# A change to a kernel

A Trainium2 kernel in raw Bass. Each change is traced through the code before it is run; then its result is given, and at the end why.

## The inputs

The reference program's inputs, by name, type and shape:

~~~text
x: float32 [128, 64, 128]
adj: float32 [64, 64]
L0_gnn_W1: float32 [128, 128]
L0_gnn_b1: float32 [128]
L0_gnn_W2: float32 [128, 128]
L0_gnn_b2: float32 [128]
L0_ffn_Wg: float32 [128, 8]
L0_ffn_bg: float32 [8]
L0_ffn_W1: float32 [8, 128, 512]
L0_ffn_b1: float32 [8, 512]
L0_ffn_W2: float32 [8, 512, 128]
L0_ffn_b2: float32 [8, 128]
L1_gnn_Wg0: float32 [128, 128]
L1_gnn_bg0: float32 [128]
L1_gnn_Wg1: float32 [128, 128]
L1_gnn_bg1: float32 [128]
L1_gnn_Wih: float32 [4, 512, 128]
L1_gnn_Whh: float32 [4, 512, 128]
L1_gnn_bih: float32 [4, 512]
L1_gnn_bhh: float32 [4, 512]
L1_ffn_W1: float32 [128, 512]
L1_ffn_b1: float32 [512]
L1_ffn_Wg: float32 [512, 8]
L1_ffn_bg: float32 [8]
L1_ffn_Wd: float32 [8, 512, 128]
L1_ffn_bd: float32 [8, 128]
~~~

## The kernel

This version passes the check below. Parts that the changes do not touch are left out, as marked.

~~~python
from contextlib import ExitStack
import concourse.bass as bass
from concourse import mybir
F32 = mybir.dt.float32
I32 = mybir.dt.int32
BF16 = mybir.dt.bfloat16
ALU = mybir.AluOpType
ACT = mybir.ActivationFunctionType
AX = mybir.AxisListType
ds = bass.ds
P = 128
N = 64
D = 128
B = 128
TILES = B * N // P
GT = 4
GROUPS = TILES // GT
GC = GT * P
HID = 512
C = HID // P
E = 8
EPS = 1e-5
SKIPS = 4
GATES = 4
FETCHES = GT
PAIR = 2 * GT
SLOT_TILE = 2 * P
REGION = -(-((B * N + E * (P - 1)) // P) // 2) * 2
SLOTS0 = 2 * REGION * P
# ... lines 30 to 36 stand in the diff
HALF = N // 2
SECT = 64
# ... lines 39 to 43 left out
SEED = 1597463007.0
AHEAD = 14
TINY = 1e-30
NUDGE = 1e-15
HUGE = 1e12
STRETCH = 4.0
# ... lines 50 to 56 stand in the diff
    pass
class Chain:
    def __init__(self, eng, sem):
        self.eng, self.sem, self.n = eng, sem, 0
# ... lines 61 to 64 left out
    def put(self, ins):
        ins.then_inc(self.sem, 1)
        self.n += 1
        return self.n
    def need(self, n):
        if n:
            self.eng.wait_ge(self.sem, n)
    def reset(self):
        if self.n:
            self.eng.wait_ge(self.sem, self.n)
            self.eng.sem_inc(self.sem, -self.n)
        self.n = 0
def sweep(eng, step, last=GROUPS, tail=0):
# ... lines 78 to 88 left out
def spectrum(nc, k, sem, A, loads, x_tok):
    with ExitStack() as own:
        def sb(name, shape, dtype=F32):
            return own.enter_context(nc.sbuf_tensor("h_" + name, shape, dtype))
# ... lines 93 to 95 left out
        M = sb("M", [N, P])
# ... lines 97 to 99 left out
        half_B, root = sb("half_B", [P, N]), sb("root", [P, N])
        deg, scale, offd = sb("deg", [P, N]), sb("scale", [P, N]), sb("offd", [N, N])
# ... lines 102 to 112 left out
        both, upper_half, lower_half = (sb(n, [P, P], BF16) for n in ("both", "upper_half", "lower_half"))
        swap, below = sb("swap", [P, P]), sb("below", [P, P])
        diag2, coup2, need = sb("diag2", [P, HALF]), sb("coup2", [P, HALF]), sb("need", [P, N])
# ... lines 116 to 124 left out
        L0, U, LU, R = (sb(n, [N, N]) for n in ("L0", "U", "LU", "R"))
        UT2, E2 = sb("UT2", [N, P]), sb("E2", [N, P])
        rows, rows2 = sb("rows", [BIAS_ROWS, P]), sb("rows2", [SKIPS * GATES, P])
        ps, ident, ones, BDU, BDUT, BDAT = k.ps, k.ident, k.ones, k.BDU, k.BDUT, k.BDAT
# ... lines 129 to 138 left out
        ch, s_load = k.ch, k.s_load
        block = own.enter_context(nc.Block())
# ... lines 141 to 193 left out
            def normalized(g, tiles):
                if g >= 2:
                    pool.wait_ge(s_tokens, g - 1)
                for j in range(tiles):
                    n = g * GT + j
                    last = pool.tensor_scalar(k.ZB[g % 2][:, j * P:(j + 1) * P], k.X[:, n, :], k.mean[:, n:n + 1],
                                              k.rstd[:, n:n + 1], ALU.subtract, ALU.mult)
                last.then_inc(s_z, 1)
# ... lines 202 to 664 left out
        last = dve.bn_stats(k.st6[:, ds(g * GT + j, 1), :].rearrange("p a s -> p (a s)"),
                            k.X[:, ds(g * GT + j, 1), :].rearrange("p a d -> p (a d)"))
# ... lines 667 to 673 left out
    link(dve.scalar_tensor_tensor(out=k.va[:, :], in0=k.va[:, :], scalar=0.25, in1=k.vb[:, :],
                                  op0=ALU.mult, op1=ALU.add))
# ... lines 676 to 687 left out
def normalize(dve, k, g, u, s_z):
    for j in range(GT):
        last = dve.tensor_scalar(k.ZB[u][:, j * P:(j + 1) * P],
                                 k.X[:, ds(g * GT + j, 1), :].rearrange("p a d -> p (a d)"),
                                 k.mean[:, ds(g * GT + j, 1)], k.rstd[:, ds(g * GT + j, 1)],
                                 ALU.subtract, ALU.mult)
    last.then_inc(s_z, 1)
def group_of(buf, g):
    return buf[:, ds(g * GT, GT), :]
# ... lines 697 to 701 left out
    s_stats, mixed, h_ready, dn_done, o_ready, back_done, added = (
        sem("a_" + n) for n in "stats mixed h dn o back added".split())
    MIX, DN, BACK = k.ps[0:2], k.ps[2:4], k.ps[4:6]
# ... lines 705 to 707 left out
        block = own.enter_context(nc.Block())
# ... lines 709 to 730 left out
        def _(act):
            for g in range(GROUPS):
                u = g % 2
                act.wait_ge(mixed, g + 1)
                if g >= 2:
                    act.wait_ge(dn_done, g - 1)
                act.activation(HT[u][:, :], MIX[u][:, :], ACT.Relu, bias=k.b_g0up[:, :]).then_inc(h_ready, 1)
# ... lines 738 to 762 left out
def pick_first(dve, link, k, scores, tiles, out, m, t):
    link(dve.tensor_reduce(out=m, in_=scores, axis=AX.X, op=ALU.max))
    link(dve.tensor_tensor(t, scores, m[:, :, None].to_broadcast([P, tiles, E]), ALU.is_equal))
    link(dve.tensor_tensor(t, t, k.prio[:, None, :].to_broadcast([P, tiles, E]), ALU.mult))
    top = k.vb[:, 0:tiles]
    link(dve.tensor_reduce(out=top, in_=t, axis=AX.X, op=ALU.max))
    link(dve.tensor_tensor(out, t, top[:, :, None].to_broadcast([P, tiles, E]), ALU.is_equal))
def rows_of_tiles(dram):
    return dram.rearrange("(t p) d -> p t d", p=P)
def keep_normalized(sp, k, z, z_ready, kept):
    zt = rows_of_tiles(z)
    def step(g, u, r):
        if isinstance(g, int) and g == GROUPS:
            return
        sp.wait_ge(z_ready, g + 1)
        sp.dma_start(group_of(zt, g), k.ZB[u][:, :].rearrange("p (t d) -> p t d", d=D)).then_inc(kept[u], 16)
# ... lines 779 to 781 left out
def gate0(nc, k, sem, z):
    s_std, s_std_done = sem("b_std"), sem("b_std_done")
    z_ready, turned, turned_sb, logits, logits_sb, s_ex, s_exd = (
        sem("b_z"), sem("b_turned"), sem("b_turned_sb"), sem("b_logits"), sem("b_logits_sb"),
        sem("b_ex"), sem("b_exd"))
    kept = [sem(f"b_kept{u}") for u in range(2)]
    TR, GA = [k.ps[0], k.ps[1]], [k.ps[2], k.ps[3]]
    with ExitStack() as own:
        m1 = own.enter_context(nc.sbuf_tensor("b_m1", [P, TILES], F32))
        m2 = own.enter_context(nc.sbuf_tensor("b_m2", [P, TILES], F32))
        ex = own.enter_context(nc.sbuf_tensor("b_ex", [P, TILES], F32))
        tm = own.enter_context(nc.sbuf_tensor("b_tm", [P, TILES, E], F32))
        block = own.enter_context(nc.Block())
        @block.sync
        def _(sp):
            keep_normalized(sp, k, z, z_ready, kept)
# ... lines 798 to 829 left out
        def _(act):
            norm_root(act, k, s_std, s_std_done)
            def step(g, u, r):
                if isinstance(g, int) and g == GROUPS:
                    return
                act.wait_ge(turned, g + 1)
                if not (isinstance(g, int) and g < 2):
                    act.wait_ge(logits, g - 1)
                act.activation(k.ZS[u][:, :], TR[u][:, :], ACT.Copy).then_inc(turned_sb, 1)
            sweep(act, step)
            act.wait_ge(s_ex, 1)
            act.activation(ex[:, :], m2[:, :], ACT.Exp).then_inc(s_exd, 1)
        @block.tensor
        def _(pe):
            def step(g, u, r):
                first, end = isinstance(g, int) and g == 0, isinstance(g, int) and g == GROUPS
                v = 1 - u
                if not end:
                    pe.wait_ge(z_ready, g + 1)
                    if not (isinstance(g, int) and g < 2):
                        pe.wait_ge(turned_sb, g - 1)
# ... lines 851 to 853 left out
                    last.then_inc(turned, 1)
                if not first:
                    pe.wait_ge(turned_sb, g)
                    if not (isinstance(g, int) and g < 3):
                        pe.wait_ge(logits_sb, g - 2)
                    for j in range(GT):
                        last = pe.matmul(GA[v][:, j * E:(j + 1) * E], k.ZS[v][:, j * P:(j + 1) * P],
                                         k.w_gate0[:, :], start=True, stop=True)
# ... lines 862 to 910 stand in the diff
                got_both = link.put(tt_(both[:, :], ve, vo, ALU.add))
                got_mean = link.put(tt_(k.mean[:, r], me, mo, ALU.add))
                link.need(got_even)
                got_even = link.put(tt_(var[:, :], var[:, :], var[:, :], ALU.mult))
                link.need(got_both)
                link.put(ts_(both[:, :], both[:, :], 1.0 / D, EPS, ALU.mult, ALU.add))
                link.need(got_mean)
# ... lines 918 to 1142 stand in the diff
    choices = [k.K1, k.K2]
    n = len(choices)
    TOT, RANK, SEATS = k.ps[0:2], k.ps[2:4], k.ps[5]
    LIST = k.ps[4][0:REGION, 0:n * P]
    DEEP = 4
    with ExitStack() as own:
        def mine(name, shape, dtype=F32):
            return own.enter_context(nc.sbuf_tensor(f"r_{name}", shape, dtype))
        M = mine("M", [P, n, E, TILES], BF16)
        S, slot, prod = (mine(x, [P, n, E, TILES]) for x in ("S", "slot", "prod"))
        ones = mine("ones", [P, E * TILES])
        cnt, nb, end, off = (mine(x, [P, n, E]) for x in ("cnt", "nb", "end", "off"))
        blocks = mine("blocks", [P, n * E], I32)
        te, ef = mine("te", [1, n * REGION, E]), mine("ef", [1, n * REGION])
        pos, before_lo, hi = (mine(x, [P, n * TILES]) for x in ("pos", "before_lo", "hi"))
        low, high = (mine(x, [P, n * TILES], I32) for x in ("low", "high"))
        above = [mine(f"above{b}", [P, P]) for b in range(DEEP)]
        ohh = [mine(f"ohh{b}", [P, REGION]) for b in range(DEEP)]
        own_seats, summed = (mine(x, [REGION, n, P]) for x in ("own_seats", "summed"))
        zero, half_token = mine("zero", [P, REGION]), mine("half_token", [P, TILES])
        program = own.enter_context(nc.Block())
# ... lines 1164 to 1241 left out
        def _(act):
            act.wait_ge(placed, 1)
            with act.Fori(0, TILES * n // DEEP) as i:
                for b in range(DEEP):
                    t, c = i * (DEEP // n) + b // n, b % n
                    act.wait_ge(oh_used, i * DEEP + (b + 1))
                    act.activation(above[b][:, :], k.irow[:, 0:P], ACT.Sign,
                                   bias=before_lo[:, ds(t + c * TILES, 1)]).then_inc(ab_ready, 1)
# ... lines 1250 to 1275 left out
    staged, w_ready, b_ready, turned, turned_sb, up, gelu, dn, y_ready, used = (
        sem("c_" + n) for n in "staged w b turned turned_sb up gelu dn y used".split())
    HALVES = SLOT_TILE // P
# ... lines 1279 to 1282 left out
    TR, UP, Y = k.ps[0:2], [k.ps[2:4], k.ps[4:6]], k.ps[6:8]
    NT, PER = SLOTS0 // SLOT_TILE, C * HALVES
# ... lines 1285 to 1287 left out
        def mine(name, shape, count=2):
            return [own.enter_context(nc.sbuf_tensor(f"c_{name}{u}", shape, F32)) for u in range(count)]
        Z = [mine(f"Z{u}_", [P, P], HALVES) for u in range(2)]
        ZT, ys, H = mine("ZT", [P, SLOT_TILE]), mine("ys", [P, HALVES, D]), mine("H", [P, C, SLOT_TILE])
        w1, b1 = ([mine(f"{name}_{u}_", [P, width], HALVES) for u in range(2)] for name, width in (("w1", HID), ("b1", C)))
        rows = mine("rows", [P, D], Y_RING)
        block = own.enter_context(nc.Block())
# ... lines 1295 to 1299 left out
            def fetch(t, h):
                pool.indirect_dma_start(Z[t % 2][h][:, :], None, z,
                                        bass.IndirectOffsetOnAxis(ap=k.sitter[:, t * HALVES + h:t * HALVES + h + 1], axis=0)
                                        ).then_inc(z_in[t % 2][h], 16)
# ... lines 1304 to 1334 left out
        def _(sp):
            def step(t, u, r):
                if isinstance(t, int) and t == NT:
                    return
                sp.wait_ge(y_ready, t + 1)
                sp.dma_start(yt[:, ds(t * HALVES, HALVES), :], ys[u][:, :, :]).then_inc(stored[u], 16)
            sweep(sp, step, NT)
            for u in range(2):
                sp.wait_ge(stored[u], 16 * (NT // 2))
# ... lines 1344 to 1479 left out
def rounds(eng, step, tiles, first, last):
    for t in range(first):
        step(t, t % DEPTH, t // DEPTH)
    with eng.Fori(0, (tiles - first - last) // DEPTH) as i:
        for j in range(first, first + DEPTH):
            step(i * DEPTH + j, j % DEPTH, i + j // DEPTH)
    for t in range(tiles - last, tiles):
        step(t, t % DEPTH, t // DEPTH)
def experts_out(nc, k, sem, z, out):
    turned, turned_sb, up, gelu, dn, biased, y_ready = (
        sem("g_" + n) for n in "turned turned_sb up gelu dn biased y".split())
    fetched = [sem(f"g_fetched{b}") for b in range(DEPTH)]
    placed = [sem(f"g_placed{b}") for b in range(DEPTH)]
    TR, UP, Y = k.ps[0:2], [k.ps[2:4], k.ps[4:6]], k.ps[6:8]
    NT, HALVES = SLOTS1 // SLOT_TILE, SLOT_TILE // P
    with ExitStack() as own:
        def mine(name, shape, count):
            return [own.enter_context(nc.sbuf_tensor(f"g_{name}{u}", shape, F32)) for u in range(count)]
        Z = [mine(f"Z{b}_", [P, ROW], HALVES) for b in range(DEPTH)]
# ... lines 1499 to 1524 stand in the diff
        def _(dve):
            b2 = k.b_dn1[:, :, :].rearrange("p e d -> p (e d)")
            def step(t, b, r):
                es = [dve.value_load(k.expert[0:1, ds(t * HALVES + h, 1)], min_val=0, max_val=E - 1) for h in range(HALVES)]
                dve.wait_ge(dn, t + 1)
                if not (isinstance(t, int) and t < DEPTH):
                    dve.wait_ge(placed[b], r * (16 * HALVES))
                for h in range(HALVES):
                    dve.tensor_tensor(ys[b][h][:, :], Y[b % 2][:, h * D:(h + 1) * D], b2[:, ds(es[h] * D, D)], ALU.add
                                      ).then_inc(biased, 1)
                for h in range(HALVES):
                    dve.wait_ge(biased, t * HALVES + (h + 1))
                    last = dve.scalar_tensor_tensor(out=ys[b][h][:, :], in0=ys[b][h][:, :], scalar=Z[b][h][:, 2 * D:2 * D + 1],
                                                    in1=Z[b][h][:, D:2 * D], op0=ALU.mult, op1=ALU.add)
                last.then_inc(y_ready, 1)
            rounds(dve, step, NT, DEPTH, 0)
        @block.scalar
        def _(act):
            def turn_out(t, u):
                act.wait_ge(turned, t + 1)
                act.activation(ZT[u][:, :], TR[u][:, 0:SLOT_TILE], ACT.Copy).then_inc(turned_sb, 1)
# ... lines 1546 to 1600 left out
    for _ in range(3):
        link(dve.tensor_tensor(t, out, half, ALU.mult))
        link(dve.tensor_tensor(t, t, out, ALU.mult))
        link(dve.scalar_tensor_tensor(out=out, in0=t, scalar=1.5, in1=out, op0=ALU.add, op1=ALU.mult))
def gnn1(nc, k, sem, y):
    (scaled, z_ready, mixed, mixed_sb, up, h_ready, dn, o_ready, mix2, h2, used, fed, gated, cell, tanh_c, hid) = (
        sem("d_" + n) for n in
        "scaled z mixed mixed_sb up h dn o mix2 h2 used fed gated cell tanhc hid".split())
    fetched = [sem(f"d_fetched{b}") for b in range(AHEAD)]
    MIX, UP, DN, MIX2, GATE = [k.ps[0], k.ps[7]], k.ps[1], k.ps[2], k.ps[3], k.ps[4:7]
    USED = [0, 2, 3]
    with ExitStack() as own:
        def pair(name):
            return [own.enter_context(nc.sbuf_tensor(f"d_{name}{u}", [P, GC], F32)) for u in range(2)]
        Y = [own.enter_context(nc.sbuf_tensor(f"d_Y{b}", [P, D], F32)) for b in range(AHEAD)]
        O, HT, HS, gi, gg, go, cs, tcs = (pair(n) for n in "O H HS gi gg go cs tc".split())
        gates = {0: gi, 2: gg, 3: go}
        bits, half, root = (own.enter_context(nc.sbuf_tensor(f"d_{n}", [P, GT], F32)) for n in ("bits", "half", "root"))
        block = own.enter_context(nc.Block())
        @block.gpsimd
        def _(pool):
            for n in range(TILES):
                b = n % AHEAD
                if n >= AHEAD:
                    pool.wait_ge(used, n + 1 - AHEAD)
                pool.indirect_dma_start(Y[b][:, :], None, y,
                                        bass.IndirectOffsetOnAxis(ap=k.seat[1][:, n:n + 1], axis=0)
                                        ).then_inc(fetched[b], 16)
# ... lines 1629 to 1825 left out
def lstm(nc, k, sem):
    fed, gate, gated, cell, tanh_c, hid = (sem("e_" + n) for n in "fed gate gated cell tanhc hid".split())
    with ExitStack() as own:
# ... lines 1829 to 1833 left out
        block = own.enter_context(nc.Block())
# ... lines 1835 to 1896 left out
        def _(dve):
# ... lines 1898 to 1930 left out
            total = base + 2 * pairs * p
            dve.wait_ge(hid, total + 2)
def gnn_ffn_kernel(nc, x, adj, g0_W1, g0_b1, g0_W2, g0_b2, f0_Wg, f0_bg, f0_W1, f0_b1, f0_W2, f0_b2,
                   g1_W0, g1_b0, g1_W1, g1_b1, Wih, Whh, bih, bhh, f1_W1, f1_b1, f1_Wg, f1_bg, f1_Wd, f1_bd, out):
    x_tok = x.rearrange("b n d -> (b n) d").rearrange("(t p) d -> p t d", p=P)
    with ExitStack() as ctx:
        def sb(name, shape, dtype=F32):
            return ctx.enter_context(nc.sbuf_tensor(name, shape, dtype))
        def sem(name):
            return ctx.enter_context(nc.semaphore(name))
        ps = [ctx.enter_context(nc.psum_tensor(f"ps{i}", [P, GC], F32)) for i in range(8)]
        X = sb("X", [P, TILES, D])
        BIG = sb("BIG", [P, B * N])
        k = Shared()
        k.ps, k.X, k.BIG = ps, X, BIG
# ... lines 1946 to 1958 stand in the diff
        k.b_up1 = k.bias_cols[:, SKIPS * GATES + E * C:BIAS_ROWS - 1]
        k.b_g0up = k.bias_cols[:, BIAS_ROWS - 1:BIAS_ROWS]
# ... lines 1961 to 1963 left out
        k.b_gate1 = sb("b_gate1", [P, E])
# ... lines 1965 to 1967 left out
        k.ident = sb("ident", [P, P])
        k.ones = sb("ones", [P, P])
# ... lines 1970 to 1974 left out
        k.irow = sb("irow", [P, IROW])
        k.token = sb("token", [P, TILES])
        k.upper = sb("upper", [P, P])
        k.ones16, k.upper16 = sb("ones16", [P, P], BF16), sb("upper16", [P, P], BF16)
# ... lines 1979 to 1990 stand in the diff
        k.ZS = [sb(f"ZS{u}", [P, GC]) for u in range(2)]
        A = sb("A", [N, P])
        k.s_load, k.ch = sem("s_load"), sem("ch")
# ... lines 1994 to 2021 left out
        spectrum(nc, k, early_sem, A, {"adj": adj, "rows": rows_of, "raw": raw_of, "rest": rest}, x_tok)
# ... lines 2023 to 2029 stand in the diff
        route_choices(nc, k, sem)
        experts_in(nc, k, sem, z0, y0)
# ... lines 2032 to 2038 stand in the diff
        'L1_gnn_Whh', 'L1_gnn_bih', 'L1_gnn_bhh', 'L1_ffn_W1', 'L1_ffn_b1', 'L1_ffn_Wg', 'L1_ffn_bg', 'L1_ffn_Wd',
        'L1_ffn_bd']
# ... lines 2041 to 2052 left out
    for i, (shape, dtype) in enumerate(_OUTS):
# ... lines 2054 to 2058 left out
~~~

## The check

Each version is built for the chip and then run in the instruction-level simulator with its race detector on. The run must end, and the outputs must be finite and agree with the reference within bounds. A version can fail by a data race, a semaphore race, a deadlock, NaN or inf, wrong values, a read of memory that it has not written, or a refusal by the build. The simulator fills memory that was never written with NaN and refuses most reads of bytes that still belong to an earlier tile. The race detector takes semaphore waits and drains, with what follows from them, as order. Queue order serves between TensorE's matmuls and transposes, except in the row-tile case below; on another engine it does not order a compute instruction's write after an earlier compute instruction's read, whatever the distance. It also counts as data races, when nothing orders them, two engines on one PSUM bank and 32-partition quadrant, reads included; two matmuls from different row tiles of one tiling mode into one bank and quadrant; and two Pool instructions in which different Q7 cores both read or both write the same 16 partitions, the cores being counted from each operand's start partition. A wait on an engine's compute instruction covers its earlier compute instructions. Most reads of SBUF or PSUM bytes last written under another tensor's name are refused, padding included.

## Change 1, to the kernel above

~~~diff
--- before.py
+++ after.py
@@ -30,7 +30,9 @@
 SLOTS1 = -(-((B * N + E * (P - 1)) // P * P) // SLOT_TILE) * SLOT_TILE
 CONSTS = 11 + E
 IROW = max(2 * REGION, P)
-ROW = 2 * D + 1
+ROW = 2 * D + 2
+STRIDE = B * N + 2 * P
+RING = 5
 NOWHERE = float(1 << 20)
 BIAS_ROWS = SKIPS * GATES + E * C + C + 1
 STEPS = N - 2
@@ -50,7 +52,7 @@
 NOW = STEPS // 2
 EARLY = (PASSES - 1) * (len(LEAVES) - 2)
 AT_ROOT = GROUPS - 1
-DEPTH, BEHIND = 4, 4
+DEPTH = 4
 Y_RING = 8
 ORDER = (1, 0, 2, 3)
 class Shared:
@@ -862,49 +864,84 @@
                     last.then_inc(logits, 1)
             sweep(pe, step)
 def gate1(nc, k, sem, z):
-    copied, lifted, added, s_sel, z_ready, turned, turned_sb, up, gelu, scores, scores_sb, logits, logits_sb, s_ex, s_exd, s_x = (
+    copied, lifted, added, s_sel, z_ready, turned, turned_sb, up, gelu, scores, scores_sb, logits, logits_sb = (
         sem(f"j_{n}") for n in
-        "copied lifted added sel z turned turned_sb up gelu scores scores_sb logits logits_sb ex exd x".split())
-    kept = [sem(f"j_kept{u}") for u in range(2)]
+        "copied lifted added sel z turned turned_sb up gelu scores scores_sb logits logits_sb".split())
+    marked, ranked, shifted, tanhed, seated, weighted, counted, s_pad = (
+        sem(f"j_{n}") for n in "marked ranked shifted tanhed seated weighted counted pad".split())
+    scattered = [sem(f"j_scattered{b}") for b in range(RING)]
+    padded = sem("j_padded")
     TR, BACK, UP, SC, GA = k.ps[0], k.ps[1], k.ps[2:6], k.ps[6], k.ps[7]
+    RANK, COUNT = GA[:, GC // 2:GC // 2 + PAIR * E], GA[:, GC // 2 + PAIR * E:GC // 2 + PAIR * E + E]
+    PAIRS, SLOT_BLOCKS = GROUPS // 2, SLOTS1 // P
     with ExitStack() as own:
-        H = [own.enter_context(nc.sbuf_tensor(f"j_H{u}", [P, C, GC], F32)) for u in range(2)]
-        sc = own.enter_context(nc.sbuf_tensor("j_sc", [P, GC], F32))
-        sel = own.enter_context(nc.sbuf_tensor("j_sel", [P, E], F32))
-        m = own.enter_context(nc.sbuf_tensor("j_m", [P, TILES], F32))
-        tm = own.enter_context(nc.sbuf_tensor("j_tm", [P, TILES, E], F32))
-        S = own.enter_context(nc.sbuf_tensor("j_S", [P, GC], F32))
-        var, both, bits, half, root = (own.enter_context(nc.sbuf_tensor(f"j_{n}", [P, PAIR], F32))
-                                       for n in ("var", "both", "bits", "half", "root"))
+        def mine(name, shape, dtype=F32):
+            return own.enter_context(nc.sbuf_tensor(f"j_{name}", shape, dtype))
+        H = [mine(f"H{u}", [P, C, GC]) for u in range(2)]
+        sc, sel, S = mine("sc", [P, GC]), mine("sel", [P, E]), mine("S", [P, GC])
+        var, both, bits, half, root = (mine(n, [P, PAIR]) for n in ("var", "both", "bits", "half", "root"))
+        best, first, total, pos = (mine(n, [P, PAIR]) for n in ("best", "first", "total", "pos"))
+        tied, tanh, prod = (mine(n, [P, PAIR, E]) for n in ("tied", "tanh", "prod"))
+        token = mine("token", [P, TILES], I32)
+        K16, sums, apart = mine("K16", [P, TILES, E], BF16), mine("sums", [P, PAIRS + 1, E], BF16), mine("apart", [P, E], BF16)
+        part, pad, stride = mine("part", [P, E]), mine("padding", [P, ROW]), mine("stride", [1, E])
+        cnt, nb, end, gap = (mine(n, [1, E]) for n in ("cnt", "nb", "end", "gap"))
+        blocks, pad_at = mine("blocks", [1, E], I32), mine("pad_at", [1, E], I32)
+        te, tg = mine("te", [1, SLOT_BLOCKS, E]), mine("tg", [1, SLOT_BLOCKS, E])
+        ef, at = mine("ef", [1, SLOT_BLOCKS]), mine("at", [1, SLOT_BLOCKS])
         block = own.enter_context(nc.Block())
+        def tiles_of(q):
+            return slice(q * PAIR, (q + 1) * PAIR)
+        def row(n):
+            return n % (RING * PAIR)
+        def rows_of_pair(q):
+            return slice(q % RING * PAIR, (q % RING + 1) * PAIR)
+        def rows_of_group(g):
+            return slice(row(g * GT), row(g * GT) + GT)
         @block.sync
         def _(sp):
-            zt = rows_of_tiles(z)
-            def step(g, u, r):
-                if isinstance(g, int) and g == GROUPS:
-                    return
-                sp.wait_ge(z_ready, g + 1)
-                sp.dma_start(group_of(zt, g)[:, :, 0:D], k.ZB[u][:, :].rearrange("p (t d) -> p t d", d=D)).then_inc(kept[u], 16)
-                sp.dma_start(group_of(zt, g)[:, :, D:2 * D], group_of(k.X, g)).then_inc(s_x, 16)
-            sweep(sp, step)
-            for u in range(2):
-                sp.wait_ge(kept[u], 16 * GROUPS // 2)
-            sp.wait_ge(s_x, 16 * GROUPS)
+            sp.wait_ge(s_sel, 1)
+            sp.dma_start(z[E * STRIDE:E * STRIDE + P, :], pad[:, :]).then_inc(padded, 16)
+            sp.wait_ge(s_pad, 1)
+            for e in range(E):
+                free = sp.value_load(pad_at[0:1, e:e + 1], min_val=0, max_val=E * STRIDE - P)
+                sp.dma_start(z[ds(free, P), :], pad[:, :]).then_inc(padded, 16)
+            sp.wait_ge(padded, 16 * (E + 1))
+        @block.gpsimd
+        def _(pool):
+            for q in range(PAIRS):
+                pool.wait_ge(weighted, q + 1)
+                pool.wait_ge(seated, q + 1)
+                for n in range(q * PAIR, (q + 1) * PAIR):
+                    pool.indirect_dma_start(z, bass.IndirectOffsetOnAxis(ap=k.seats[:, 0, n:n + 1], axis=0),
+                                            k.R[:, row(n), :], None, bounds_check=E * STRIDE - 1, oob_is_err=False
+                                            ).then_inc(scattered[q % RING], 16)
+            for b in range(RING):
+                pool.wait_ge(scattered[b], 16 * PAIR * len(range(b, PAIRS, RING)))
         @block.vector
         def _(dve):
             link = Chain(dve, k.ch)
+            stt, tt_, ts_ = dve.scalar_tensor_tensor, dve.tensor_tensor, dve.tensor_scalar
             link.put(dve.tensor_reduce(out=sel[:, :], in_=k.ident[:, :].rearrange("p (c q) -> p q c", c=C)[:, 0:E, :],
                                        axis=AX.X, op=ALU.add))
-            stt, tt_, ts_ = dve.scalar_tensor_tensor, dve.tensor_tensor, dve.tensor_scalar
+            link.put(ts_(token[:, :], k.token[:, :], -1.0, None, ALU.add))
+            link.put(dve.memset(sums[:, 0, :], 0.0))
+            link.put(ts_(apart[:, :], k.irow[:, 0:E], float(STRIDE // P), None, ALU.mult))
+            link.put(ts_(stride[:, :], k.irow[0:1, 0:E], float(STRIDE), None, ALU.mult))
+            link(dve.memset(pad[:, :], 0.0))
+            link(ts_(pad[:, ROW - 1:ROW].bitcast(I32), k.irow[:, 0:1], NOWHERE, None, ALU.add))
+            dve.sem_inc(s_sel, 1)
             def back(g):
+                x = k.R[:, rows_of_group(g), D:2 * D]
                 dve.wait_ge(lifted, g + 1)
-                tt_(group_of(k.X, g), group_of(k.X, g), BACK[:, :].rearrange("p (t d) -> p t d", d=D), ALU.add).then_inc(added, 1)
+                if g >= 2 * RING:
+                    dve.wait_ge(scattered[g // 2 % RING], 16 * PAIR * (g // 2 // RING))
+                tt_(x, group_of(k.X, g), BACK[:, :].rearrange("p (t d) -> p t d", d=D), ALU.add).then_inc(added, 1)
                 dve.wait_ge(added, g + 1)
-                for j in range(GT):
-                    link.put(dve.bn_stats(k.st6[:, ds(g * GT + j, 1), :].rearrange("p a s -> p (a s)"),
-                                          k.X[:, ds(g * GT + j, 1), :].rearrange("p a d -> p (a d)")))
+                for n in range(g * GT, (g + 1) * GT):
+                    link.put(dve.bn_stats(k.st6[:, n, :], k.R[:, row(n), D:2 * D]))
             def scale(q):
-                r = ds(q * PAIR, PAIR)
+                r = tiles_of(q)
                 me, ve, mo, vo = (k.st6[:, r, n] for n in (1, 2, 4, 5))
                 link.need(link.n)
                 got_even = link.put(tt_(var[:, :], me, mo, ALU.subtract))
@@ -918,225 +955,178 @@
                 link(ts_(k.mean[:, r], k.mean[:, r], 0.5, None, ALU.mult))
                 link(stt(out=var[:, :], in0=var[:, :], scalar=0.25, in1=both[:, :], op0=ALU.mult, op1=ALU.add))
                 inverse_root(dve, link, k, var[:, :], k.rstd[:, r], bits[:, :], half[:, :], root[:, :])
+            def normalized(g):
+                for n in range(g * GT, (g + 1) * GT):
+                    last = ts_(k.R[:, row(n), 0:D], k.R[:, row(n), D:2 * D], k.mean[:, n:n + 1], k.rstd[:, n:n + 1],
+                               ALU.subtract, ALU.mult)
+                last.then_inc(z_ready, 1)
+            def pick(q):
+                of = tiles_of(q)
+                dve.wait_ge(logits_sb, 2 * q + 2)
+                link(dve.tensor_reduce(out=best[:, :], in_=k.LG[:, of, :], axis=AX.X, op=ALU.max))
+                got = link.put(tt_(tied[:, :, :], k.LG[:, of, :], best[:, :, None].to_broadcast([P, PAIR, E]), ALU.is_equal))
+                tt_(k.LG[:, of, :], k.LG[:, of, :], best[:, :, None].to_broadcast([P, PAIR, E]), ALU.subtract).then_inc(shifted, 1)
+                link.need(got)
+                link(tt_(tied[:, :, :], tied[:, :, :], k.prio[:, None, :].to_broadcast([P, PAIR, E]), ALU.mult))
+                link(dve.tensor_reduce(out=first[:, :], in_=tied[:, :, :], axis=AX.X, op=ALU.max))
+                tt_(K16[:, of, :], tied[:, :, :], first[:, :, None].to_broadcast([P, PAIR, E]), ALU.is_equal).then_inc(marked, 1)
+            def add_up(q):
+                dve.wait_ge(marked, q + 1)
+                link(dve.tensor_reduce(out=part[:, :], in_=K16[:, tiles_of(q), :].rearrange("p t e -> p e t"), axis=AX.X, op=ALU.add))
+                link(tt_(sums[:, q + 1, :], sums[:, q, :], part[:, :], ALU.add))
+            def weigh(q):
+                dve.wait_ge(tanhed, q + 1)
+                link.put(dve.tensor_copy(k.R[:, rows_of_pair(q), ROW - 1].bitcast(I32), token[:, tiles_of(q)]))
+                link(ts_(tanh[:, :, :], tanh[:, :, :], -1.0, 1.0, ALU.mult, ALU.add))
+                link(dve.reciprocal(tanh[:, :, :], tanh[:, :, :]))
+                link(dve.tensor_reduce(out=total[:, :], in_=tanh[:, :, :], axis=AX.X, op=ALU.add))
+                link(ts_(total[:, :], total[:, :], 2.0, -float(E), ALU.mult, ALU.add))
+                dve.reciprocal(k.R[:, rows_of_pair(q), 2 * D], total[:, :]).then_inc(weighted, 1)
+            def seat(q):
+                dve.wait_ge(ranked, q + 1)
+                link(tt_(prod[:, :, :], RANK.rearrange("p (t e) -> p t e", e=E), K16[:, tiles_of(q), :], ALU.mult))
+                link(dve.tensor_reduce(out=pos[:, :], in_=prod[:, :, :], axis=AX.X, op=ALU.add))
+                dve.tensor_copy(k.seats[:, 0, tiles_of(q)], pos[:, :]).then_inc(seated, 1)
             for g in range(3):
                 back(g)
                 if g == 1:
                     scale(0)
-            link.reset()
-            normalize(dve, k, 0, 0, z_ready)
-            def step(g, u, r):
-                first = isinstance(g, int) and g == 0
-                v, before = 1 - u, r - 1 + u
-                if not first:
+            normalized(0)
+            for g in range(GROUPS + 1):
+                if g > 0:
                     dve.wait_ge(scores, g)
-                    if not (isinstance(g, int) and g < 2):
+                    if g >= 2:
                         dve.wait_ge(logits, g - 1)
                     dve.tensor_copy(sc[:, :], SC[:, :]).then_inc(scores_sb, 1)
-                if not (isinstance(g, int) and g >= GROUPS - 1):
-                    if not first:
-                        dve.wait_ge(turned, g)
-                        dve.wait_ge(kept[v], before * 16 + 16)
-                    normalize(dve, k, g + 1, v, z_ready)
-                if not (isinstance(g, int) and g >= GROUPS - 3):
+                if g < GROUPS - 1:
+                    normalized(g + 1)
+                if g % 2 and g >= 3:
+                    pick((g - 3) // 2)
+                if g < GROUPS - 3:
                     back(g + 3)
-                if not first:
+                if g % 2 and g >= 3:
+                    add_up((g - 3) // 2)
+                if g > 0:
                     dve.wait_ge(logits, g)
-                    dve.tensor_tensor(group_of(k.LG, g - 1), GA[:, 0:GT * E].rearrange("p (t e) -> p t e", e=E),
-                                      k.b_gate1[:, None, :].to_broadcast([P, GT, E]), ALU.add).then_inc(logits_sb, 1)
-                if u == 0 and not (isinstance(g, int) and g >= GROUPS - 2):
-                    scale(r + 1)
+                    tt_(group_of(k.LG, g - 1), GA[:, 0:GT * E].rearrange("p (t e) -> p t e", e=E),
+                        k.b_gate1[:, None, :].to_broadcast([P, GT, E]), ALU.add).then_inc(logits_sb, 1)
+                if g % 2 == 0 and g < GROUPS - 2:
+                    scale(g // 2 + 1)
+                if g % 2 and g >= 3:
+                    weigh((g - 3) // 2)
+                    seat((g - 3) // 2)
                 link.reset()
-            sweep(dve, step, tail=2)
-            dve.wait_ge(logits_sb, GROUPS)
-            pick_first(dve, link, k, k.LG[:, :, :], TILES, k.K1[:, :, :], m[:, :], tm[:, :, :])
-            dve.tensor_tensor(k.LG[:, :, :], k.LG[:, :, :], m[:, :, None].to_broadcast([P, TILES, E]),
-                              ALU.subtract).then_inc(s_ex, 1)
-            dve.wait_ge(s_exd, 1)
-            link(dve.tensor_reduce(out=m[:, :], in_=tm[:, :, :], axis=AX.X, op=ALU.add))
-            link(dve.reciprocal(k.W1[:, :], m[:, :]))
+            pick(PAIRS - 1)
+            add_up(PAIRS - 1)
+            dve.sem_inc(counted, 1)
+            weigh(PAIRS - 1)
+            seat(PAIRS - 1)
+            dve.wait_ge(counted, 2)
+            link(dve.tensor_copy(cnt[:, :], COUNT[0:1, :]))
+            tt_(pad_at[:, :], cnt[:, :], stride[:, :], ALU.add).then_inc(s_pad, 1)
+            link(ts_(blocks[:, :], cnt[:, :], float(P - 1), None, ALU.add))
+            link(ts_(blocks[:, :], blocks[:, :], P.bit_length() - 1, None, ALU.logical_shift_right))
+            link(dve.tensor_copy(nb[:, :], blocks[:, :]))
+            link.put(ts_(gap[:, :], nb[:, :], -float(P), float(STRIDE), ALU.mult, ALU.add))
+            link(dve.tensor_tensor_scan(end[:, :], k.ones[0:1, 0:E], nb[:, :], 0.0, ALU.mult, ALU.add))
+            link(tt_(te[:, :, :], k.irow[0:1, 0:SLOT_BLOCKS, None].to_broadcast([1, SLOT_BLOCKS, E]),
+                     end[0:1, None, :].to_broadcast([1, SLOT_BLOCKS, E]), ALU.is_ge))
+            link.put(tt_(tg[:, :, :], te[:, :, :], gap[0:1, None, :].to_broadcast([1, SLOT_BLOCKS, E]), ALU.mult))
+            link(dve.tensor_reduce(out=ef[:, :], in_=te[:, :, :], axis=AX.X, op=ALU.add))
+            link.put(ts_(k.expert[:, 0:SLOT_BLOCKS], ef[:, :], float(E - 1), None, ALU.min))
+            link(dve.tensor_reduce(out=at[:, :], in_=tg[:, :, :], axis=AX.X, op=ALU.add))
+            link(stt(out=at[:, :], in0=k.irow[0:1, 0:SLOT_BLOCKS], scalar=float(P), in1=at[:, :], op0=ALU.mult, op1=ALU.add))
+            link(ts_(k.base[:, :], at[:, :], float(E * STRIDE), None, ALU.min))
             link.reset()
         @block.scalar
         def _(act):
             def turn_back(g):
-                if not (isinstance(g, int) and g < 1):
+                if g >= 1:
                     act.wait_ge(lifted, g)
                 act.activation(S[:, :].rearrange("h (b t) -> h b t", t=N),
                                sequences(k.BIG, g).rearrange("h t b -> h b t"), ACT.Copy).then_inc(copied, 1)
+            def tanh_of(q):
+                act.wait_ge(shifted, q + 1)
+                if q >= 1:
+                    act.wait_ge(weighted, q)
+                act.activation(tanh[:, :, :], k.LG[:, tiles_of(q), :], ACT.Tanh, scale=0.5).then_inc(tanhed, 1)
             for g in range(3):
                 turn_back(g)
-            def step(g, u, r):
-                if isinstance(g, int) and g == GROUPS:
-                    return
+            for g in range(GROUPS):
+                u = g % 2
                 act.wait_ge(turned, g + 1)
-                if not (isinstance(g, int) and g < 2):
+                if g >= 2:
                     act.wait_ge(up, (g - 1) * C)
                 act.activation(k.ZS[u][:, :], TR[:, :], ACT.Copy).then_inc(turned_sb, 1)
-                if not (isinstance(g, int) and g >= GROUPS - 3):
+                if g < GROUPS - 3:
                     turn_back(g + 3)
                 for c in range(C):
                     act.wait_ge(up, g * C + (c + 1))
-                    if c == 0 and not (isinstance(g, int) and g < 2):
+                    if c == 0 and g >= 2:
                         act.wait_ge(scores, g - 1)
                     act.activation(H[u][:, c, :], UP[c][:, :], ACT.Gelu, bias=k.b_up1[:, c:c + 1]).then_inc(gelu, 1)
-            sweep(act, step, tail=2)
-            act.wait_ge(s_ex, 1)
-            act.activation(tm[:, :, :], k.LG[:, :, :], ACT.Exp).then_inc(s_exd, 1)
+                    if c == 1 and g % 2 and g >= 3:
+                        tanh_of((g - 3) // 2)
+            tanh_of(PAIRS - 1)
         @block.tensor
         def _(pe):
             def lift(g):
                 pe.wait_ge(copied, g + 1)
-                if not (isinstance(g, int) and g < 1):
+                if g >= 1:
                     pe.wait_ge(added, g)
                 for j in range(GT):
                     c = slice(j * P, (j + 1) * P)
                     last = pe.transpose(BACK[:, c], S[:, c], k.ident[:, :])
                 last.then_inc(lifted, 1)
+            def rank(q):
+                pe.wait_ge(marked, q + 1)
+                if q >= 1:
+                    pe.wait_ge(seated, q)
+                marks = K16[:, tiles_of(q), :].rearrange("p t e -> p (t e)")
+                pe.matmul(RANK, k.ones16[:, :], apart[:, None, :].to_broadcast([P, PAIR, E]), start=True, stop=False)
+                pe.matmul(RANK, k.ones16[:, :], sums[:, q:q + 1, :].to_broadcast([P, PAIR, E]), start=False, stop=False)
+                for n in range(1, PAIR):
+                    pe.matmul(RANK[:, n * E:PAIR * E], k.ones16[:, :], marks[:, 0:(PAIR - n) * E], start=False, stop=False)
+                pe.matmul(RANK, k.upper16[:, :], marks, start=False, stop=True).then_inc(ranked, 1)
             for g in range(3):
                 lift(g)
-            def step(g, u, r):
-                first, end = isinstance(g, int) and g == 0, isinstance(g, int) and g == GROUPS
-                v = 1 - u
-                if not end:
+            for g in range(GROUPS + 1):
+                u, v = g % 2, 1 - g % 2
+                if g < GROUPS:
                     pe.wait_ge(z_ready, g + 1)
-                    if not first:
+                    if g > 0:
                         pe.wait_ge(turned_sb, g)
                     for j in range(GT):
-                        c = slice(j * P, (j + 1) * P)
-                        last = pe.transpose(TR[:, c], k.ZB[u][:, c], k.ident[:, :])
+                        last = pe.transpose(TR[:, j * P:(j + 1) * P], k.R[:, row(g * GT + j), 0:D], k.ident[:, :])
                     last.then_inc(turned, 1)
-                if not first:
+                if g > 0:
                     pe.wait_ge(gelu, g * C)
-                    if not (isinstance(g, int) and g < 2):
+                    if g >= 2:
                         pe.wait_ge(scores_sb, g - 1)
                     for c in range(C):
                         o = slice(c * P // C, (c + 1) * P // C)
                         last = pe.matmul(SC[o, :], k.w_gate1[:, c, :], H[v][:, c, :], start=True, stop=True)
                     last.then_inc(scores, 1)
-                if not end:
+                if g < GROUPS:
                     pe.wait_ge(turned_sb, g + 1)
                     for c in range(C):
                         pe.matmul(UP[c][:, :], k.w_up1[:, c * P:(c + 1) * P], k.ZS[u][:, :],
                                   start=True, stop=True).then_inc(up, 1)
-                if not (isinstance(g, int) and g >= GROUPS - 3):
+                if g < GROUPS - 3:
                     lift(g + 3)
-                if not first:
+                if g > 0:
                     pe.wait_ge(scores_sb, g)
-                    if not (isinstance(g, int) and g < 2):
+                    if g >= 2:
                         pe.wait_ge(logits_sb, g - 1)
                     for j in range(GT):
                         last = pe.matmul(GA[:, j * E:(j + 1) * E], sc[:, j * P:(j + 1) * P], sel[:, :],
                                          start=True, stop=True)
                     last.then_inc(logits, 1)
-            sweep(pe, step, tail=2)
-def route(nc, k, sem, tag, choice, slots, beside):
-    marks, counted, oh_ready, ab_ready, oh_used, listed, placed = (
-        sem(f"{tag}_{n}") for n in "marks counted oh ab used listed placed".split())
-    cols_ = slots // P
-    RANK, TOT, SEATS = k.ps[0], k.ps[1], k.ps[3]
-    LIST = k.ps[2][0:cols_, 0:P]
-    s_kept, s_beside = sem(f"{tag}_kept"), sem(f"{tag}_beside")
-    DEEP = 4
-    with ExitStack() as own:
-        def mine(name, shape, dtype=F32):
-            return own.enter_context(nc.sbuf_tensor(f"{tag}_{name}", shape, dtype))
-        M = mine("M", [P, E, TILES], BF16)
-        S, slot, prod = (mine(x, [P, E, TILES]) for x in ("S", "slot", "prod"))
-        ones = mine("ones", [P, E * TILES])
-        cnt, nb, end, off = (mine(x, [P, E]) for x in ("cnt", "nb", "end", "off"))
-        blocks = mine("blocks", [P, E], I32)
-        te, ef = mine("te", [1, cols_, E]), mine("ef", [1, cols_])
-        pos, before_lo, hi, half_token = (mine(x, [P, TILES]) for x in ("pos", "before_lo", "hi", "half_token"))
-        seat, low, high = (mine(x, [P, TILES], I32) for x in ("seat", "low", "high"))
-        above = [mine(f"above{b}", [P, P]) for b in range(DEEP)]
-        ohh = [mine(f"ohh{b}", [P, cols_]) for b in range(DEEP)]
-        own_seats, summed = (mine(x, [cols_, P]) for x in ("own_seats", "summed"))
-        zero, empty = mine("zero", [P, cols_]), mine("empty", [P, cols_])
-        program = own.enter_context(nc.Block())
-        @program.sync
-        def _(sp):
-            sp.dma_start(rows_of_tiles(beside)[:, :, 2 * D:2 * D + 1], k.W1[:, :, None],
-                         allow_slow_non_contiguous=True).then_inc(s_beside, 16)
-            sp.wait_ge(s_beside, 16)
-        @program.vector
-        def _(dve):
-            link = Chain(dve, k.ch)
-            tt_, ts_, stt = dve.tensor_tensor, dve.tensor_scalar, dve.scalar_tensor_tensor
-            flat = "p e t -> p (e t)"
-            dve.tensor_copy(M[:, :, :], choice[:, :, :].rearrange("p t e -> p e t")).then_inc(marks, 1)
-            link.put(dve.memset(zero[:, :], 0.0))
-            link.put(ts_(half_token[:, :], k.token[:, :], 0.5, None, ALU.mult))
-            link(dve.memset(ones[:, :], 1.0))
-            dve.wait_ge(counted, 1)
-            link(dve.tensor_tensor_scan(S[:, :, :].rearrange(flat), ones[:, :], TOT[:, :], 0.0, ALU.mult, ALU.add))
-            link.put(dve.tensor_copy(cnt[:, 0:1], S[:, 0, TILES - 1:TILES]))
-            got = link.put(tt_(cnt[:, 1:E], S[:, 1:E, TILES - 1], S[:, 0:E - 1, TILES - 1], ALU.subtract))
-            dve.wait_ge(counted, 2)
-            link.put(tt_(slot[:, :, :].rearrange(flat), S[:, :, :].rearrange(flat), RANK[:, :], ALU.add))
-            link.need(got)
-            link(ts_(blocks[:, :], cnt[:, :], float(P - 1), None, ALU.add))
-            link(ts_(blocks[:, :], blocks[:, :], P.bit_length() - 1, None, ALU.logical_shift_right))
-            link(dve.tensor_copy(nb[:, :], blocks[:, :]))
-            link(dve.tensor_tensor_scan(end[:, :], ones[:, 0:E], nb[:, :], 0.0, ALU.mult, ALU.add))
-            link(tt_(off[:, :], end[:, :], nb[:, :], ALU.subtract))
-            link(stt(out=off[:, :], in0=off[:, :], scalar=float(P), in1=cnt[:, :], op0=ALU.mult, op1=ALU.add))
-            link(tt_(off[:, :], off[:, :], S[:, :, TILES - 1], ALU.subtract))
-            link(tt_(slot[:, :, :], slot[:, :, :], off[:, :, None].to_broadcast([P, E, TILES]), ALU.add))
-            link(tt_(prod[:, :, :], slot[:, :, :], M[:, :, :], ALU.mult))
-            link(dve.tensor_reduce(out=pos[:, :], in_=prod[:, :, :].rearrange("p e t -> p t e"), axis=AX.X, op=ALU.add))
-            link(dve.tensor_copy(seat[:, :], pos[:, :]))
-            got_low = link.put(ts_(low[:, :], seat[:, :], P - 1, None, ALU.bitwise_and))
-            got_high = link.put(ts_(high[:, :], seat[:, :], P.bit_length() - 1, None, ALU.logical_shift_right))
-            link.need(got_low)
-            link.put(ts_(before_lo[:, :], low[:, :], -1.0, 0.5, ALU.mult, ALU.add))
-            link.need(got_high)
-            link.put(dve.tensor_copy(hi[:, :], high[:, :]))
-            link.reset()
-            dve.sem_inc(placed, 1)
-            dve.sem_inc(oh_used, DEEP)
-            with dve.Fori(0, TILES // DEEP) as i:
-                for b in range(DEEP):
-                    t = i * DEEP + b
-                    dve.wait_ge(oh_used, i * DEEP + (b + 1))
-                    ts_(ohh[b][:, :], k.irow[:, 0:cols_], hi[:, ds(t, 1)], half_token[:, ds(t, 1)],
-                        ALU.is_equal, ALU.mult).then_inc(oh_ready, 1)
-            got = link.put(tt_(te[:, :, :], k.irow[0:1, 0:cols_, None].to_broadcast([1, cols_, E]),
-                               end[0:1, None, :].to_broadcast([1, cols_, E]), ALU.is_ge))
-            dve.wait_ge(listed, 1)
-            link(dve.tensor_copy(summed[:, :], LIST))
-            tt_(own_seats[:, 1:P], summed[:, 1:P], summed[:, 0:P - 1], ALU.subtract).then_inc(s_kept, 1)
-            tt_(own_seats[:, 0:1], summed[:, 0:1], summed[:, P - 1:P], ALU.add).then_inc(s_kept, 1)
-            link.need(got)
-            link(dve.tensor_reduce(out=ef[:, :], in_=te[:, :, :], axis=AX.X, op=ALU.add))
-            link.put(ts_(k.expert[:, 0:cols_], ef[:, :], float(E - 1), None, ALU.min))
-            dve.wait_ge(listed, 2)
-            link.put(ts_(k.sitter[:, 0:cols_], SEATS[:, 0:cols_], -1.0, 0.0, ALU.add, ALU.max))
-            link(ts_(empty[:, :], SEATS[:, 0:cols_], 0.0, NOWHERE, ALU.is_equal, ALU.mult))
-            link(stt(out=k.place[:, 0:cols_], in0=SEATS[:, 0:cols_], scalar=-1.0, in1=empty[:, :], op0=ALU.add, op1=ALU.add))
-            link.reset()
-        @program.scalar
-        def _(act):
-            act.wait_ge(placed, 1)
-            with act.Fori(0, TILES // DEEP) as i:
-                for b in range(DEEP):
-                    act.wait_ge(oh_used, i * DEEP + (b + 1))
-                    act.activation(above[b][:, :], k.irow[:, 0:P], ACT.Sign,
-                                   bias=before_lo[:, ds(i * DEEP + b, 1)]).then_inc(ab_ready, 1)
-        @program.tensor
-        def _(pe):
-            pe.wait_ge(marks, 1)
-            pe.matmul(TOT[:, :], k.ones16[:, :], M[:, :, :].rearrange("p e t -> p (e t)"), start=True, stop=True).then_inc(counted, 1)
-            pe.matmul(RANK[:, :], k.upper16[:, :], M[:, :, :].rearrange("p e t -> p (e t)"),
-                      start=True, stop=True).then_inc(counted, 1)
-            pe.wait_ge(placed, 1)
-            pe.matmul(LIST, zero[:, :], ones[:, 0:P], start=True, stop=False)
-            with pe.Fori(0, TILES // DEEP) as i:
-                for b in range(DEEP):
-                    pe.wait_ge(oh_ready, i * DEEP + (b + 1))
-                    pe.wait_ge(ab_ready, i * DEEP + (b + 1))
-                    pe.matmul(LIST, ohh[b][:, :], above[b][:, :], start=False, stop=False).then_inc(oh_used, 1)
-            pe.matmul(LIST, zero[:, :], ones[:, 0:P], start=False, stop=True).then_inc(listed, 1)
-            pe.wait_ge(s_kept, 2)
-            pe.transpose(SEATS[:, 0:cols_], own_seats[:, :], k.ident[0:cols_, 0:cols_]).then_inc(listed, 1)
+                if g % 2 and g >= 3:
+                    rank((g - 3) // 2)
+            rank(PAIRS - 1)
+            pe.wait_ge(counted, 1)
+            pe.matmul(COUNT, k.ones16[:, :], sums[:, PAIRS, :], start=True, stop=True).then_inc(counted, 1)
 def route_choices(nc, k, sem):
     marks, counted, oh_ready, ab_ready, oh_used, listed, placed, s_kept = (
         sem(f"r_{n}") for n in "marks counted oh ab used listed placed kept".split())
@@ -1499,26 +1489,24 @@
         ys = [mine(f"ys{b}_", [P, D], HALVES) for b in range(DEPTH)]
         ZT, H = mine("ZT", [P, SLOT_TILE], 2), mine("H", [P, C, SLOT_TILE], 2)
         block = own.enter_context(nc.Block())
+        @block.sync
+        def _(sp):
+            def fetch(t, b, r):
+                if not (isinstance(t, int) and t < DEPTH):
+                    sp.wait_ge(placed[b], r * (16 * HALVES))
+                for h in range(HALVES):
+                    at = sp.value_load(k.base[0:1, ds(t * HALVES + h, 1)], min_val=0, max_val=E * STRIDE)
+                    sp.dma_start(Z[b][h][:, :], z[ds(at, P), :]).then_inc(fetched[b], 16)
+            rounds(sp, fetch, NT, DEPTH, 0)
         @block.gpsimd
         def _(pool):
-            def fetch(t):
-                if t >= DEPTH:
-                    pool.wait_ge(y_ready, t - DEPTH + 1)
-                for h in range(HALVES):
-                    pool.indirect_dma_start(Z[t % DEPTH][h][:, :], None, z,
-                                            bass.IndirectOffsetOnAxis(ap=k.sitter[:, t * HALVES + h:t * HALVES + h + 1], axis=0)
-                                            ).then_inc(fetched[t % DEPTH], 16)
-            def place(t):
+            for t in range(NT):
+                b = t % DEPTH
                 pool.wait_ge(y_ready, t + 1)
                 for h in range(HALVES):
-                    pool.indirect_dma_start(out, bass.IndirectOffsetOnAxis(ap=k.place[:, t * HALVES + h:t * HALVES + h + 1], axis=0),
-                                            ys[t % DEPTH][h][:, :], None, bounds_check=B * N - 1, oob_is_err=False
-                                            ).then_inc(placed[t % DEPTH], 16)
-            for t in range(NT + BEHIND):
-                if t < NT:
-                    fetch(t)
-                if t >= BEHIND:
-                    place(t - BEHIND)
+                    pool.indirect_dma_start(out, bass.IndirectOffsetOnAxis(ap=Z[b][h][:, ROW - 1:ROW].bitcast(I32), axis=0),
+                                            ys[b][h][:, :], None, bounds_check=B * N - 1, oob_is_err=False
+                                            ).then_inc(placed[b], 16)
             for b in range(DEPTH):
                 pool.wait_ge(placed[b], 16 * HALVES * len(range(b, NT, DEPTH)))
         @block.vector
@@ -1946,13 +1934,15 @@
         k.w_g0 = sb("w_g0", [P, 2, D])
         k.w_g1 = sb("w_g1", [P, 2, D])
         k.w_gate0 = sb("w_gate0", [P, E])
-        k.w_up0 = sb("w_up0", [P, E, HID])
-        k.w_dn0 = sb("w_dn0", [P, E, C, D])
+        spent = sb("spent", [P, 2 * E * HID + 2 * SKIPS * GATES * P])
+        k.w_up0 = spent[:, 0:E * HID].rearrange("p (e h) -> p e h", e=E)
+        k.w_dn0 = spent[:, E * HID:2 * E * HID].rearrange("p (e c d) -> p e c d", e=E, c=C)
+        k.R = spent[:, 0:RING * PAIR * ROW].rearrange("p (n w) -> p n w", w=ROW)
         k.w_up1 = sb("w_up1", [P, HID])
         k.w_gate1 = sb("w_gate1", [P, C, P // C])
         k.w_dn1 = sb("w_dn1", [P, E, C, D])
-        k.w_ihT = sb("w_ihT", [P, SKIPS * GATES, P])
-        k.w_hhT = sb("w_hhT", [P, SKIPS * GATES, P])
+        k.w_ihT, k.w_hhT = (spent[:, o:o + SKIPS * GATES * P].rearrange("p (n q) -> p n q", q=P)
+                            for o in (2 * E * HID, 2 * E * HID + SKIPS * GATES * P))
         k.bias_cols = sb("bias_cols", [P, BIAS_ROWS])
         k.b_lstm = k.bias_cols[:, 0:SKIPS * GATES]
         k.b_up0 = k.bias_cols[:, SKIPS * GATES:SKIPS * GATES + E * C]
@@ -1979,12 +1969,12 @@
         k.prio = sb("prio", [P, E])
         k.LG = sb("LG", [P, TILES, E])
         k.K1, k.K2 = sb("K1", [P, TILES, E]), sb("K2", [P, TILES, E])
-        k.place = k.K2[:, :, :].rearrange("p t e -> p (t e)")[:, 0:SLOTS1 // P].bitcast(I32)
         k.W1, k.W2 = sb("W1", [P, TILES]), sb("W2", [P, TILES])
         k.seats = sb("seats", [P, 2, TILES], I32)
         k.seat = [k.seats[:, c, :] for c in range(2)]
         k.sitter = sb("sitter", [P, SLOTS0 // P], I32)
         k.expert = sb("expert", [1, SLOTS0 // P], I32)
+        k.base = sb("base", [1, SLOTS1 // P], I32)
         k.st6 = sb("st6", [P, TILES, 6])
         k.mean, k.rstd, k.va, k.vb = (sb(n, [P, TILES]) for n in ("mean", "rstd", "va", "vb"))
         k.ZB = [sb(f"ZB{u}", [P, GC]) for u in range(2)]
@@ -2023,7 +2013,7 @@
         nc.clear_and_free_semaphores(early)
         nc.all_engine_barrier()
         z0 = nc.dram_tensor("z0", (B * N, D), F32, kind="Internal").ap()
-        z1 = nc.dram_tensor("z1", (B * N, ROW), F32, kind="Internal").ap()
+        z1 = nc.dram_tensor("z1", (E * STRIDE + P, ROW), F32, kind="Internal").ap()
         y0 = nc.dram_tensor("y0", (SLOTS0, D), F32, kind="Internal").ap()
         layer_gnn0(nc, k, sem)
         gate0(nc, k, sem, z0)
@@ -2032,7 +2022,6 @@
         gnn1(nc, k, sem, y0)
         lstm(nc, k, sem)
         gate1(nc, k, sem, z1)
-        route(nc, k, sem, "t", k.K1, SLOTS1, z1)
         experts_out(nc, k, sem, z1, out.rearrange("b n d -> (b n) d"))
 _INS = ['x', 'adj', 'L0_gnn_W1', 'L0_gnn_b1', 'L0_gnn_W2', 'L0_gnn_b2', 'L0_ffn_Wg', 'L0_ffn_bg', 'L0_ffn_W1',
         'L0_ffn_b1', 'L0_ffn_W2', 'L0_ffn_b2', 'L1_gnn_Wg0', 'L1_gnn_bg0', 'L1_gnn_Wg1', 'L1_gnn_bg1', 'L1_gnn_Wih',
~~~

### Trace

1. The hunks, in the diff's order.
- Constants: ROW becomes 258, STRIDE = 8192 + 256 = 8448, RING = 5. BEHIND goes.
- gate1: rewritten unrolled, with semaphores marked, ranked, shifted, tanhed, seated, weighted, counted, pad, padded and scattered[5]. RANK and COUNT lie in ps[7] beside the logits. Rows are built in k.R and scattered to z.
- route(): removed.
- experts_out: block loads from k.base on sync, scatter index taken from Z's last column.
- Allocation: spent holds w_up0, w_dn0, w_ihT, w_hhT and k.R. k.place goes, k.base is new, and z1 has E*STRIDE + P = 67712 rows.

2. Numbers. TILES = 64, GROUPS = 16, PAIR = 8, PAIRS = 8, C = 4. SLOTS1 = ceil(9088/256)*256 = 9216, so SLOT_BLOCKS = 72 and NT = 36. REGION = 72, so IROW = 144, and `k.irow[0:1, 0:SLOT_BLOCKS, None]` stays inside it.

3. Does k.R fit over the spent weights? It takes 5*8*258 = 10320 floats of 2*4096 + 2*2048 = 12288. It overlays the layer 0 weights, w_ihT and the first 80 columns of w_hhT. gate1 runs after lstm, and no printed gate1 line reads those weights. The bytes stay under the one name "spent". Each R row is written before its scatter: 0:D by normalized, D:2D by back, column 2D by the reciprocal in weigh, and the last column by the token copy in weigh. `link` orders the token copy before `weighted`.

4. Is a ring row reused too early? back(g) waits on scattered when g >= 10. At g = 10 it waits scattered[0] >= 128, which is pair 0's eight scatters of 16. At g = 14 it waits scattered[2] >= 128. Pair 0's scatter needs weighted 1 and seated 1, both reached at DVE trip 3, while back(10) is in trip 7. No cycle. PE's transposes of pair 0's rows precede scores long since awaited by DVE.

5. Is apart exact in bf16? 66*e has maximum 462 = 2*231, and 330 = 2*165 and 396 = 4*99 also fit eight significant bits. Summed over 128 rows the result is 8448*e, which is exact.

6. PSUM bank ps[7], PE side. `RANK, COUNT = GA[:, GC // 2:...]` puts RANK at columns 256 to 319 of the same 2 KiB bank as the logits at columns 0 to 31. All writes span 128 partitions. At trip g = 3, PE waits `scores_sb, 3` and `logits_sb, 2`, issues the four logits matmuls for group 2, and the last raises logits to 3. Then `if g % 2 and g >= 3: rank(0)` waits only `marked, 1` (q = 0, so no seated wait) and writes RANK through ten matmuls: apart, sums, seven shifted, upper.

7. The same bank, DVE side at g = 3. The order is: copy SC (scores_sb 3), normalized(4), pick(0), which raises marked to 1, back(6), add_up(0), `dve.wait_ge(logits, g)` with g = 3, then `tt_(group_of(k.LG, g - 1), GA[:, 0:GT * E]...)`, which raises logits_sb to 3. So marked 1 is given before the read of GA.

8. Is there an edge from that read of GA to rank(0)? PE's waits up to rank(0) are z_ready 4, turned_sb 3 and 4, gelu 12, scores_sb 3 and 2, copied 7, added 6, logits_sb 2 and marked 1. On DVE, added 6 is back(5) in trip 2. None follows the read, and logits_sb 3 is first required at PE trip 4 (`logits_sb, g - 1`), after rank(0). The other direction orders only the logits matmuls before the read, since rank comes after the increment that DVE awaits. Nothing separates the DVE read of ps[7] from the PE writes of ps[7]. Disjoint columns do not help: the Trainium skill's PSUM page says engines collide by bank and 32-partition quadrant, whatever the address.

9. Middle trip, g = 9, q = 3. rank waits marked 4 (pick(3), before the GA read of trip 9) and seated 3 (trip 7). The group 8 logits read is again free against it. At the end, rank(7) needs marked 8 from pick(7), which awaits logits_sb 16, so that one is ordered. The fault repeats for g = 3, 5, ..., 15.

10. The opposite crossing: seat(0) reads RANK after `ranked, 1`. PE's next write to the bank is the logits at trip 4, after `scores_sb, 4`, given by a DVE copy later than seat(0). That closes it. COUNT waits counted 1, after add_up(7). Yet seat(7) reads RANK on DVE after `ranked, 8` while PE may write COUNT, with counted 1 given before seat(7). That is a second bank conflict of the same kind.

11. Values of RANK. The removed route used slot = S + RANK + off, where S is an inclusive scan and off subtracts only earlier experts' totals. That forces RANK to be minus a within-tile count for 0-based seats. The new code adds sums of earlier tiles and `range(1, PAIR)` only, without the own tile's total, then `upper16` unchanged. Seats would then lie below the intended place by the own tile's count, and negative for expert 0 in tile 0. The fill of upper16 is left out, so this rests on the old formula. It would show only later, once the rows are scattered into z.

12. experts_out: the scatter waits y_ready, which covers the load. A block's reload waits placed[b] at r*32, two scatters of 16 each. Both engines' trips match at 36. No hang appears. k.expert and k.base are written before the block ends.

13. Weighing. The unordered PE write and DVE read on ps[7] occurs at trip 3 of gate1 on every schedule, as a missing order, before the scattered rows are consumed. The seat values, if wrong, are met later. The forecast is a data race in the form of a PSUM bank conflict between rank(0) and the logits read.

Verdict before the run: it fails with a data race (chance of passing: 4 in 100).

### Result

The version failed with a data race.

~~~text
PsumBankConflict: PSUM bank conflict (core 0): DVE READ(ps7) and the earlier PE WRITE(ps7) both use PSUM bank 7, partitions 0-31, and nothing orders them: the earlier instruction is PE instruction #2811 and engine DVE is only synchronized with PE instructions through #2801.
Prior Instruction I-16221 :  PE Matmult out=[dt.float32@ps7_set+256:[[512, 128], [1, 64]]] in=[dt.bfloat16@j_K16_set:[[512, 128], [1, 64]], dt.bfloat16@upper16_set:[[128, 128], [1, 128]]] start_tensor_calc=False stop_tensor_calc=True tile_size=(128, 128) tile_position=(0, 0)  update:S[j_ranked]++1
Current Instruction I-15188 : DVE TensorTensor wait:S[j_logits]>=3 out=[dt.float32@LG_set+64:[[512, 128], [1, 32]]] in=[dt.float32@ps7_set:[[512, 128], [1, 32]], dt.float32@b_gate1_set:[[8, 128], [0, 4], [1, 8]]] op=AluOpType.add  update:S[j_logits_sb]++1
~~~

## Trying a fix

Step 8 found it: PE #2811 is `rank(0)`'s upper16 matmul on ps7, the DVE instruction is trip 3's logits read, and #2801 is the awaited `logits` 3. Step 10's COUNT write has the same gap. Step 11's missing own-tile count in RANK also needs mending.

~~~diff
--- before.py
+++ after.py
@@ -1086,5 +1086,5 @@
                 pe.matmul(RANK, k.ones16[:, :], apart[:, None, :].to_broadcast([P, PAIR, E]), start=True, stop=False)
                 pe.matmul(RANK, k.ones16[:, :], sums[:, q:q + 1, :].to_broadcast([P, PAIR, E]), start=False, stop=False)
-                for n in range(1, PAIR):
+                for n in range(PAIR):
                     pe.matmul(RANK[:, n * E:PAIR * E], k.ones16[:, :], marks[:, 0:(PAIR - n) * E], start=False, stop=False)
                 pe.matmul(RANK, k.upper16[:, :], marks, start=False, stop=True).then_inc(ranked, 1)
@@ -1124,7 +1124,9 @@
                     last.then_inc(logits, 1)
                 if g % 2 and g >= 3:
+                    pe.wait_ge(logits_sb, g)
                     rank((g - 3) // 2)
             rank(PAIRS - 1)
             pe.wait_ge(counted, 1)
+            pe.wait_ge(seated, PAIRS)
             pe.matmul(COUNT, k.ones16[:, :], sums[:, PAIRS, :], start=True, stop=True).then_inc(counted, 1)
 def route_choices(nc, k, sem):
~~~

Each in-loop rank now follows that trip's logits read, and COUNT follows seat(7). DVE reaches both increments before needing the held matmuls, so no cycle appears. The n = 0 matmul adds the own tile's total that the old formula paired with upper16; its fill is left out, so it is likely, not certain. Overlap checks between the padding DMAs and the scatters into z remain the main unseen risk. Chance of passing: 66 in 100.

The patched version passed the check.

The run confirms that the three edits, in two hunks, pass together; the patched version was not run on a chip. The two waits cure the bank conflicts, with no change to where the ranks and the count lie. They give up the overlap of rank with the trip's logits read, and of `COUNT` with seat(7). Neither the `seated` wait nor `range(PAIR)` was tested alone. That the own-tile mend was needed rests on an inference about `upper16`'s left-out fill, as the forecast admits.

## Why change 1 failed

The message and the Trainium skill's PSUM page give the deciding rule: two engines on one bank and quadrant collide even at disjoint columns. In the older kernel `GA` held only logits in gate1, and ranking ran in route's own Block. That page says the chip does not arbitrate, raises `PSUM_COLLISION` and mostly returns wrong data to readers. A chip would be harmed when the accesses overlap (not run).

The trace in hindsight. The verdict before the run was right. Step 8 decided it and holds, and the message bears out steps 6 to 8. Step 10's second conflict, seat(7) against the `COUNT` write, was not shown by a run of its own; the patched version orders it. Step 11 inferred the fill of `upper16`, which is left out, from the removed slot formula. The patched version adds the own tile's total and passes, which supports the inference; the failing version's seat values were not reported, and the term was not tested alone.

To carry over. When a new result is placed in spare columns of a PSUM bank that another engine already reads, check that in every 32-partition quadrant they share, the new matmuls and that read are ordered one way or the other, since a wait for the data the matmuls consume need not do it. Check the same for the new result's reader and the next writer of the bank.
